# A change to a kernel

A Trainium2 kernel in raw Bass. Each change is traced through the code before it is run; then its result is given, and at the end why.

## The inputs

From the reference program:

~~~python
kernel_name = 'mk_macaron_d1_jaxref_r4_0ed17a'
~~~

The reference program's inputs, by name, type and shape:

~~~text
L0_attn_x: float32 [4, 1024, 512]
L0_attn_W_in: float32 [2048, 512]
L0_attn_conv_w: float32 [1024, 4]
L0_attn_conv_b: float32 [1024]
L0_attn_Wx: float32 [160, 1024]
L0_attn_dt_ln_w: float32 [128]
L0_attn_b_ln_w: float32 [16]
L0_attn_c_ln_w: float32 [16]
L0_attn_Wdt: float32 [1024, 128]
L0_attn_dt_bias: float32 [1024]
L0_attn_A: float32 [1024, 16]
L0_attn_D: float32 [1024]
L0_attn_Wout: float32 [512, 1024]
L0_ffn_gate_w: float32 [1408, 512]
L0_ffn_up_w: float32 [1408, 512]
L0_ffn_down_w: float32 [512, 1408]
L0_ffn_gate_s: float32 [1408]
L0_ffn_up_s: float32 [1408]
L0_ffn_down_s: float32 [512]
~~~

## The kernel

This version passes the check below. Parts that the changes do not touch are left out, as marked.

~~~python
from contextlib import ExitStack
import numpy as np
import concourse.bass as bass
from concourse import mybir
P = 128
TC = 512
NCH = 8
H = 512
NI = 8
N = 16
J = 11
R = 128
HALO = 3
SLOTS = 3
DWELL = 12.0
ISSUE, LAND = 0.42, 2.5
LATE = {"pe": 0.3, "act": 0.08, "dve": 0.08, "pool": 0.1}
SLACK = 0.3
PEF = 1.0
LAG = 3
CUT = 2
OPENING = (("ffn1", 0), ("prep_in", 0), ("dt0", 0), ("dt1", 0), ("gates", 0), ("dt2", 0), ("dt3", 0))
ROUND = (("ffn1",0),("dt1",1),("post",LAG),("dt2",1),("prep_in",0),("dt3",1),("ffn2",LAG),("dt0",0))
NT = 2
RANK = {"z": {}, "l": dict(pe=0, act=0, dve=0, pool=0, slack=SLACK), "c": dict(act=1, dve=1, pool=1, slack=SLACK),
        "m": dict(pe=1, act=1, dve=1, pool=1, slack=SLACK), "d": dict(act=2, dve=2, pool=2, slack=SLACK),
        "t": dict(pe=0, dve=3, act=3), "s": dict(act=4, dve=4, pool=4)}
GU, DN, WIN, WO = 0, 2 * J, 3 * J, 3 * J + 16
NPIECE = 3 * J + 16 + 8
EPS = 1e-5
F32 = mybir.dt.float32
F32R = mybir.dt.float32r
ALU = mybir.AluOpType
ACT = mybir.ActivationFunctionType
C_GS, C_US, C_DS, C_CW, C_CB, C_DTB, C_D, C_A = 0, 11, 22, 26, 58, 66, 74, 82
C_TLN = 210
NCONST = 211
class Counter:
    def __init__(self, handle):
        self.handle = handle
        self.n = 0
        self.own = None
    def up(self, by):
        self.n += by
        return (self, self.n)
def span(eng, n, block):
    if eng == "pe":
        return PEF * (0.107 if block else max(n / 2400.0, 0.107))
    if eng == "act":
        return 0.22 + n / 1200.0
    if eng == "dve":
        return 0.14 + n / 960.0
    return 0.13 + n / 455.0
class Thread:
    def __init__(self, rank, streams, counter, name, engines):
        self.rank = rank
        self.streams = streams
        self.c = {e: counter(f"{name}_{e}") for e in engines}
        for e in engines:
            self.c[e].own = e
    def put(self, eng, key, waits, fn, sem, time, table=None):
        waits = [w for w in waits if w is not None]
        self.streams.setdefault((eng, key), (self.rank, []))[1].append((waits, fn, sem, time, table))
    def op(self, eng, fn, *waits, n=TC, table=None):
        done = self.c[eng].up(1)
        self.put(eng, id(self), waits, fn, (self.c[eng], 1), span(eng, n, False), table)
        return done
    def matmul(self, fn, *waits, n=TC, block=False, last=False):
        done = self.c["pe"].up(1) if last else None
        self.put("pe", id(self), waits, fn, (self.c["pe"], 1) if last else None, span("pe", n, block))
        return done
    def dma(self, counter, out, in_, *waits):
        done = counter.up(16)
        size = 4
        for d in out.shape:
            size *= d
        self.put("sp", id(counter), waits, lambda e: e.dma_start(out, in_), (counter, 16), size / 370e3)
        return done
def merge(streams, start, begun=None):
# ... lines 80 to 89 left out
    while left:
        best = None
        for eng, those in by_engine.items():
            free = clock.get(eng, 0.0)
            for rank, k in those:
# ... lines 95 to 106 left out
                else:
# ... lines 108 to 111 left out
                    if best is None or cost < best[0]:
                        best = (cost, at, eng, k)
        assert best is not None, "the streams wait for each other"
        _, at, eng, k = best
        waits, fn, sem, time, tab = streams[k][1][heads[k]]
        heads[k] += 1
        left -= 1
        order.setdefault(eng, []).append((waits, fn, sem, at))
        if eng == "sp":
            clock[eng] = at + ISSUE
            dma[0] = max(dma[0], at + ISSUE) + time
            end = max(dma[0], at) + LAND
        else:
            if eng == "act" and tab:
# ... lines 126 to 128 left out
                table[0] = tab
            end = at + time
            clock[eng] = end
            end += LATE[eng]
        if sem is not None:
            c, by = sem
            c_now = reach.get((c, "now"), start.get(c, 0)) + by
# ... lines 136 to 139 left out
def play(eng, items, passed):
    for waits, fn, sem, _ in items:
        for counter, value in waits:
            if passed.get(counter, 0) < value:
                passed[counter] = value
                eng.wait_ge(counter.handle, value)
        ins = fn(eng)
        if sem is not None:
            ins.then_inc(sem[0].handle, sem[1])
def macaron(nc, x_in, wp_in, wx_in, wdt_in, const_in, lnw_in, ds_in, ident_in, out):
    ctx = ExitStack()
    with ctx:
        def sb(name, shape, dt=F32):
            return ctx.enter_context(nc.sbuf_tensor(name, shape, dt))
        counters = []
        def counter(name):
            counters.append(Counter(ctx.enter_context(nc.semaphore(name))))
            return counters[-1]
        def dram(name, shape, dt=F32):
            return nc.dram_tensor(name, shape, dt).ap()
# ... lines 160 to 164 left out
        sg_d = dram("sg_d", [NCH, NI, P, TC])
        dl_d = dram("dl_d", [NCH, NI, P, TC])
        du_d = dram("du_d", [NCH, NI, P, TC])
        b_d = dram("b_d", [NCH, N, TC])
        y_d = dram("y_d", [NCH * TC, NI * P])
        wring = sb("wring", [P, SLOTS, 2, 512], F32R)
        wxs = sb("wxs", [P, 2, NI, R + 2 * N], F32R)
        wdts = sb("wdts", [P, 2, NI * P], F32R)
        xnb = sb("xnb", [P, 4, H])
        xT = sb("xT", [P, 2, 4, TC], F32R)
        act = sb("act", [P, 2, J, TC], F32R)
        th = sb("th", [P, 2, TC])
        aa = sb("aa", [P, 3, TC])
        hd = sb("hd", [P, 3, TC])
        tb = sb("tb", [P, 8, TC])
        tsT = sb("tsT", [P, 2, TC], F32R)
        ssb = sb("ssb", [P, 4, R + 2 * N])
        ssq = sb("ssq", [P, 4, 3])
        rr = sb("rr", [P, 4, 3])
        bn = sb("bn", [P, 4, 32])
        bT = sb("bT", [P, P])
        st = sb("st", [P, 4, 6])
        mv = sb("mv", [P, 4, 2])
        ve = sb("ve", [P, 4])
        rs = sb("rs", [P, 4])
        nb = sb("nb", [P, 4])
        mhalf = sb("mhalf", [P, 12])
        hsave = sb("hsave", [P, NI, 4])
        cst = sb("cst", [P, NCONST])
        csh = sb("csh", [P, 11 + 11 + 4 + 40])
        lnw = sb("lnw", [P, 2 * N])
        ident = sb("ident", [P, P])
        losum = sb("losum", [P, WIN])
        lored = sb("lored", [P, 4])
        flag = sb("flag", [1, 1])
        spx = sb("spx", [P, 2, TC])
        spe = sb("spe", [P, 2, TC])
        spw = sb("spw", [P, 2, TC])
        dls = sb("dls", [P, 4, TC])
        dus = sb("dus", [P, 4, TC])
        bring = sb("bring", [P, 2, TC])
# ... lines 206 to 208 left out
        carry = sb("carry", [P, N, NI])
        cT = sb("cT", [P, 4, 4, N])
        pm = [ctx.enter_context(nc.psum_tensor(f"pm{i}", [P, 512], F32)) for i in range(6 - NT)]
        pa = [ctx.enter_context(nc.psum_tensor(f"pa{i}", [P, 512], F32)) for i in range(2)]
        pt = [ctx.enter_context(nc.psum_tensor(f"pt{i}", [P, 512], F32)) for i in range(NT)]
        streams = {}
        ENG = ("act", "dve", "pool", "pe")
        Z = Thread(RANK["z"], streams, counter, "z", ENG)
        M = Thread(RANK["m"], streams, counter, "m", ENG)
        L = Thread(RANK["l"], streams, counter, "l", ENG)
        D = Thread(RANK["d"], streams, counter, "d", ENG)
        S = Thread(RANK["s"], streams, counter, "s", ENG)
        T = Thread(RANK["t"], streams, counter, "t", ENG)
        C = Thread(RANK["c"], streams, counter, "c", ENG)
        threads = (Z, M, L, D, S, T, C)
        def ld(name, n=1):
            return [counter(f"{name}{i}") for i in range(n)]
        l_const, l_w, l_wst = ld("l_const"), ld("l_w", SLOTS), ld("l_wst", 4)
        l_xn, l_x, st_x, st_xn = ld("l_xn")[0], ld("l_x")[0], ld("st_x")[0], ld("st_xn")[0]
        st_u, st_g, st_dl, l_u = ld("st_u", 2), ld("st_g", 2), ld("st_dl")[0], ld("l_u", 5)
        st_b, l_y, l_g = ld("st_b")[0], ld("l_y", 2), ld("l_g", 6)
        l_dl, l_du, l_b, st_y = ld("l_dl", 4), ld("l_du", 4), ld("l_b", 2), ld("st_y", 2)
        l_ud, st_du = ld("l_ud")[0], ld("st_du")[0]
        stores = []
        def col(i, n=1):
            return cst[:, i:i + n]
        H_GS, H_US, H_DS, H_CW, H_CB = 0, 11, 22, 26, 58
        hc = lambda i: csh[:, i:i + 1]
        c0 = l_const[0]
        for dst, src in ((cst[:, :], const_in), (ident[:, :], ident_in),
                         (lnw[:, :], lnw_in.broadcast_to([P, 2 * N])), (dsb[:, :], ds_in.broadcast_to([P, H]))):
            t_const = Z.dma(c0, dst, src)
        t_half = Z.op("pool", lambda e: e.memset(mhalf[:, :], -0.5))
        t_bn0 = Z.op("pool", lambda e: e.memset(bn[:, :, :], 0.0))
        t_h1 = Z.op("dve", lambda e: e.tensor_scalar(csh[:, 0:11], col(C_GS, 11), 0.5, None, ALU.mult), t_const)
        Z.op("dve", lambda e: e.tensor_tensor(csh[:, 11:22], csh[:, 0:11], col(C_US, 11), ALU.mult), t_h1)
        t_dsb = Z.op("dve", lambda e: e.tensor_scalar(dsb[:, :], dsb[:, :], 0.5, None, ALU.mult))
        t_csh = Z.op("dve", lambda e: e.tensor_scalar(csh[:, 22:66], col(C_DS, 44), 0.5, None, ALU.mult))
        def stats(tt, t_x):
            t = L.op("dve", lambda e: e.bn_stats(st[:, tt, :], tb[:, 4 + tt, :]), t_x)
            return L.op("dve", lambda e: e.bn_aggr(mv[:, tt, :], st[:, tt, :]), t, n=16)
        def normalise(free, ln_out, s, c, t_mv):
            t = L.op("dve", lambda e: e.tensor_scalar(ve[:, :], mv[:, :, 1], EPS, None, ALU.add), t_mv, n=16)
            t = L.op("pool", lambda e: e.tensor_tensor(rs[:, :], ve[:, :], mhalf[:, 0:4], ALU.pow), t, t_half, n=900)
            t = L.op("dve", lambda e: e.scalar_tensor_tensor(
                nb[:, :], mv[:, :, 0], -1.0, rs[:, :], ALU.mult, ALU.mult), t, n=4)
            for tt in range(4):
                t_xn = L.op("act", lambda e, tt=tt: e.activation(
                    tb[:, tt, :], tb[:, 4 + tt, :], ACT.Identity, bias=nb[:, tt:tt + 1],
                    scale=rs[:, tt:tt + 1]), t, *free.get("tb0", ()))
            dst = xn_d[s][c * TC:(c + 1) * TC, :].rearrange("(t p) h -> p t h", p=P)
            ln_out[s, c] = L.dma(st_xn, dst, tb[:, 0:4, :], t_xn)
# ... lines 261 to 263 left out
        def pre_norm(free, ln_out, c):
            t = M.dma(l_x, tb[:, 4:8, :], x_in[c * TC:(c + 1) * TC, :].rearrange("(t p) h -> p t h", p=P),
                      *free.get("tb4", ()))
            for tt in range(4):
                t_mv = stats(tt, t)
            free["tb4"] = ()
            return normalise(free, ln_out, 0, c, t_mv)
        first_free, first_ln = {}, {}
        t_xn0 = pre_norm(first_free, first_ln, 0)
        l_wx, l_wd = ld("l_wx", 2), ld("l_wd")[0]
        def split_small():
            wxv = wxs[:, :, :, :].rearrange("p a k n -> p a (k n)")
# ... lines 276 to 293 left out
        def load_raw(n):
            r = raw_no[0] % 4
            raw_no[0] += 1
            return r, Z.dma(l_raw[r], sbuf[:, 0, r, :], wp_in[n], raw_free[r])
        def stage_checked(n, hi, r, t_raw, waits):
            t_hi = Z.op("act", lambda e: e.activation(hi, sbuf[:, 0, r, :], ACT.Copy), t_raw, *waits)
            raw_free[r] = check_tok[0] = Z.op("dve", lambda e: e.scalar_tensor_tensor(
                sbuf[:, 0, r, :], sbuf[:, 0, r, :], 1.0, hi.bitcast(F32),
                ALU.mult, ALU.not_equal, accum_out=losum[:, n:n + 1]), t_hi)
            t_s = piece_ready[n] = Z.dma(st_p[r], wsp[n, :, 0, :], hi.bitcast(F32), t_hi)
            return t_hi, (t_s, check_tok[0])
        def stage_whole(n, both, r, t_raw, waits):
            t_hi = Z.op("act", lambda e: e.activation(both[:, 0, :], sbuf[:, 0, r, :], ACT.Copy), t_raw, *waits)
            raw_free[r] = t_lo = Z.op("dve", lambda e: e.tensor_tensor(
                both[:, 1, :], sbuf[:, 0, r, :], both[:, 0, :], ALU.subtract), t_hi)
            t_s = piece_ready[n] = Z.dma(st_q[r], wsp[n], both.bitcast(F32), t_lo)
            return t_lo, (t_s,)
        def split_pieces(todo):
            raw = [load_raw(n) for n in todo[0:3]]
            for i, n in enumerate(todo):
                raw += [load_raw(n) for n in todo[i + 3:i + 4]]
                r, t_raw = raw[i]
                _, part_free[r] = stage_whole(n, parts[:, r, :, :].bitcast(F32R), r, t_raw, part_free[r])
        def work_out_flag():
            t = Z.op("dve", lambda e: e.tensor_reduce(lored[:, 0:1], losum[:, :], mybir.AxisListType.X, ALU.add),
                     check_tok[0], n=WIN)
            t = Z.op("dve", lambda e: e.tensor_scalar(lored[:, 1:2], lored[:, 0:1], 0.0, None, ALU.is_gt), t, n=1)
            t_one = Z.op("pool", lambda e: e.memset(lored[:, 2:3], 1.0), n=1)
            t = Z.matmul(lambda e: e.matmul(pt[0][0:1, 0:1], lored[:, 1:2], lored[:, 2:3], start=True, stop=True),
                         t, t_one, n=1, last=True)
            return Z.op("dve", lambda e: e.tensor_copy(flag[:, :], pt[0][0:1, 0:1]), t, n=1)
        begun = {}
        t_small = [None]
        def build(light, first=False):
# ... lines 328 to 359 left out
            def piece(n):
                k = ring_pos[1]
                assert plan[k][0] == n, (k, plan[k], n)
                while ring_pos[0] < min(k + SLOTS, len(plan)):
                    if ring_pos[0] >= SLOTS and ring_pos[0] - SLOTS >= k:
                        break
                    ring_load()
                ring_pos[1] += 1
                return (slot0 + k) % SLOTS, ring_tok[k]
            def release(slot, tok):
                t_slot_free[slot] += (tok,)
            bank_n = [begun.get("bank_n", 0)]
            bank_free = list(begun.get("bank_free", [()] * (6 - NT)))
            def bank():
                b = bank_n[0] % (6 - NT)
                bank_n[0] += 1
                return b, bank_free[b]
            PARTS = ((0, 0), (0, 1), (1, 0))
            HALF = ((0, 0), (0, 1))
            def mm(b, lhs, rhs, nk, n, waits, pairs=PARTS):
                total = len(pairs) * nk
                i = 0
                for pw, px in pairs:
                    for k in range(nk):
                        i += 1
                        f = lambda e, pw=pw, px=px, k=k, first=(i == 1), end=(i == total): e.matmul(
                            pm[b][:, 0:n], lhs(pw, k), rhs(px, k), start=first, stop=end)
                        t = M.matmul(f, *(waits if i == 1 else ()), n=n, last=(i == total))
                return t
            def turn(b, blocks, waits):
                for i, (dst, src) in enumerate(blocks):
                    f = lambda e, dst=dst, src=src: e.matmul(dst, src, ident[:, :], is_transpose=True,
                                                             start=True, stop=True)
                    w = tuple(waits) if i == 0 else ()
                    t = M.matmul(f, *w, block=True, last=(i == len(blocks) - 1))
                return t
            free = {}
            def freed(name):
                return free.get(name, ())
            def split(b_or_src, hi, lo, t_src, hi_eng="act", lo_eng="dve", waits=()):
                t_hi = M.op(hi_eng, lambda e: e.activation(hi, b_or_src, ACT.Copy), t_src, *waits)
                t_lo = M.op(lo_eng, lambda e: e.tensor_tensor(lo, b_or_src, hi, ALU.subtract), t_hi)
                return t_hi, t_lo
            def load_xn(s, c, ready):
                src = xn_d[s][c * TC:(c + 1) * TC, :].rearrange("(t p) h -> p t h", p=P)
                return M.dma(l_xn, xnb[:, :, :], src, *freed("xnb"), *ready)
            def make_xT(t_in, src=xnb):
                toks = []
                for k in range(4):
                    b, w = bank()
                    t = turn(b, [(pm[b][:, t * P:(t + 1) * P], src[:, t, k * P:(k + 1) * P])
                                 for t in range(4)], (t_in, *w))
                    t_hi, t_lo = split(pm[b][:, :], xT[:, 0, k, :], xT[:, 1, k, :], t, waits=freed("xT"))
                    bank_free[b] = (t_hi, t_lo)
                    toks += [t_hi, t_lo]
# ... lines 415 to 422 left out
            free.update(begun.get("free", first_free))
            def tail(nk, first_piece, scale, t_act, x_src, x_dst, s, c, last_out=False):
                if first:
                    t_x = None
                else:
                    t_x = M.dma(l_x, tb[:, 4:8, :], x_src[c * TC:(c + 1) * TC, :].rearrange("(t p) h -> p t h", p=P),
                                *freed("tb4"), *x_ready.get((id(x_src), c), ()))
                one = light and nk == J
                pairs = HALF if one else PARTS
                banks = [bank() for tt in range(4)]
                for k in range(nk):
                    half = k % 2 if one else 0
                    if half == 0:
                        slot, t_w = piece(first_piece + k)
                    for tt in range(4):
                        b, w = banks[tt]
                        for pw, px in pairs:
                            i, end = (pw, px) == (0, 0), (pw, px) == pairs[-1]
                            f = lambda e, b=b, pw=pw + half, px=px, k=k, tt=tt, slot=slot, start=(i and k == 0), stop=(end and k == nk - 1): e.matmul(
                                pm[b][:, :], act[:, px, k, tt * P:(tt + 1) * P], wring[:, slot, pw, :],
                                start=start, stop=stop)
                            ws = ((t_w, *t_act[k]) if i and tt == 0 else ()) + (tuple(w) if i and k == 0 else ())
                            last = end and (tt == 3 or k == nk - 1)
                            t = M.matmul(f, *ws, last=last)
                            if last and k == nk - 1:
                                banks[tt] = (b, t)
                    if half == 1 or not one or k == nk - 1:
                        release(slot, t)
                free["act"] = (t,)
                for tt in range(4):
                    b, t = banks[tt]
                    if scale is None:
                        t_o = M.op("dve", lambda e, b=b, tt=tt: e.tensor_tensor(
                            tb[:, tt, :], pm[b][:, :], dsb[:, :], ALU.mult), t, *freed("tb0"))
                        t_r = M.op("pool", lambda e, tt=tt: e.tensor_tensor(
                            tb[:, 4 + tt, :], tb[:, tt, :], tb[:, 4 + tt, :], ALU.add), t_o, t_x)
                    else:
                        t_r = t_o = M.op("dve", lambda e, b=b, tt=tt: e.scalar_tensor_tensor(
                            tb[:, 4 + tt, :], pm[b][:, :], scale, tb[:, 4 + tt, :], ALU.mult, ALU.add), t, t_x)
                    bank_free[b] = (t_o,)
                    if not last_out:
                        t_mv = stats(tt, t_r)
                if scale is None:
                    free["tb0"] = (t_r,)
                t_s = M.dma(st_x, x_dst[c * TC:(c + 1) * TC, :].rearrange("(t p) h -> p t h", p=P),
                            tb[:, 4:8, :], t_r)
                x_ready[id(x_dst), c] = (t_s,)
                free["tb4"] = (t_s,)
                if last_out:
                    stores.append(t_s)
                else:
                    t_xn = normalise(free, ln_out, s, c, t_mv)
                    if s == 1 and c == 0:
                        first_xn.append(t_xn)
            def ffn(one, c):
                s_in, s_out = (0, 1) if one else (2, None)
                if first:
                    t_xT = make_xT(t_xn0, tb)
                else:
                    t_xT = make_xT(xn_tok.pop((s_in, c)))
                    prefetch()
                a_tok = []
                for j in range(J):
                    r, q = j % 3, j % 2
                    slot, t_w = piece(GU + 2 * j)
                    b, w = bank()
                    t = gemm(b, slot, t_w, w, t_xT, 0 if light else None)
                    t_th = M.op("act", lambda e, b=b, q=q, j=j: e.activation(
                        th[:, q, :], pm[b][:, :], ACT.Tanh, scale=hc(H_GS + j)), t, *freed(("th", q)), table="tanh")
                    t_a = M.op("dve", lambda e, b=b, r=r, q=q: e.scalar_tensor_tensor(
                        aa[:, r, :], th[:, q, :], 1.0, pm[b][:, :], ALU.add, ALU.mult), t_th, *freed(("aa", r)))
                    free["th", q] = (t_a,)
                    bank_free[b] = (t_a,)
                    if not light:
                        slot, t_w = piece(GU + 2 * j + 1)
                    b, w = bank()
                    t = gemm(b, slot, t_w, w, t_xT, 1 if light else None)
                    t_h = M.op("dve", lambda e, b=b, r=r, j=j: e.scalar_tensor_tensor(
                        hd[:, r, :], aa[:, r, :], hc(H_US + j), pm[b][:, :], ALU.mult, ALU.mult),
                        t, t_a, *freed(("hd", r)))
                    bank_free[b] = (t_h,)
                    free["aa", r] = (t_h,)
                    t_hi, t_lo = split(hd[:, r, :], act[:, 0, j, :], act[:, 1, j, :], t_h, lo_eng="pool", waits=freed("act"))
                    free["hd", r] = (t_hi, t_lo)
                    a_tok.append((t_hi, t_lo))
                free["xT"] = (t,)
                if one:
                    tail(J, DN, None, a_tok, x_in, x2_d, 1, c)
                else:
                    tail(J, DN, None, a_tok, x3_d, out, None, c, last_out=True)
            def gemm(b, slot, t_w, w, t_xT, half=None):
                t = mm(b, lambda p, k: wring[:, slot, p if half is None else half, k * P:(k + 1) * P],
                       lambda p, k: xT[:, p, k, :], 4, TC, (t_w, *w, *t_xT), PARTS if half is None else HALF)
                if half != 0:
                    release(slot, t)
                return t
            scan_ready = {}
            post_ready = {}
            halves = {}
            def prep_in(c):
                even = c % 2 == 0
                src, t_in = (tb, first_xn[-1]) if c == 0 else (xnb, xn_tok.pop((1, c)))
                t_xT = make_xT(t_in, src)
                if c + 1 < NCH:
                    pre_norm(free, ln_out, c + 1)
                prefetch(0 if c == 0 else 1)
                u_tok, g_tok = [], []
                for i in range(NI):
                    r = i % 2
                    if c == 0 and light and i == NI - SLOTS + 1:
                        split_pieces(later)
                    slot, t_w = piece(WIN + i)
                    b, w = bank()
                    t = gemm(b, slot, t_w, w, t_xT)
                    cw = lambda k, i=i: hc(H_CW + 4 * i + k)
                    t_c = C.op("act", lambda e, b=b, r=r, i=i, cw=cw: e.activation(
                        aa[:, r, :], pm[b][:, :], ACT.Identity, bias=hc(H_CB + i), scale=cw(3)),
                        t, *freed(("aa", r)))
                    if even:
                        hs_tok[i] = C.op("dve", lambda e, b=b, i=i: e.tensor_copy(
                            hsave[:, i, 0:HALO], pm[b][:, TC - HALO:TC]), t_c, n=1)
                    for k in range(1, 4):
                        t_c = C.op("dve", lambda e, b=b, r=r, k=k, cw=cw: e.scalar_tensor_tensor(
                            aa[:, r, k:TC], pm[b][:, 0:TC - k], cw(3 - k), aa[:, r, k:TC], ALU.mult, ALU.add),
                            t_c)
                        if not even:
                            t_c = C.op("dve", lambda e, i=i, r=r, k=k, cw=cw: e.scalar_tensor_tensor(
                                aa[:, r, 0:k], hsave[:, i, HALO - k:HALO], cw(3 - k), aa[:, r, 0:k],
                                ALU.mult, ALU.add), t_c, hs_tok[i], n=1)
                    t_th = C.op("act", lambda e, b=b, r=r: e.activation(pm[b][:, :], aa[:, r, :], ACT.Tanh),
                                t_c, table="tanh")
                    t_u = C.op("dve", lambda e, b=b, r=r: e.scalar_tensor_tensor(
                        hd[:, r, :], pm[b][:, :], 1.0, aa[:, r, :], ALU.add, ALU.mult), t_th, *freed(("hd", r)))
                    free["aa", r] = (t_u,)
                    bank_free[b] = (t_u,)
                    t_hi = C.op("act", lambda e, r=r, i=i: e.activation(act[:, 0, i, :], hd[:, r, :], ACT.Copy),
                                t_u, *freed("act"))
                    t_lo = C.op("pool", lambda e, r=r, i=i: e.tensor_tensor(
                        act[:, 1, i, :], hd[:, r, :], act[:, 0, i, :], ALU.subtract), t_hi)
                    t_st = C.dma(st_u[r], u_d[c, i], hd[:, r, :], t_u)
                    u_tok.append(t_st)
                    free["hd", r] = (t_hi, t_lo, t_st)
                    if c and i < NI - 2:
                        g_tok.append(gate(c, i, t_xT))
# ... lines 567 to 572 left out
            def gates(c):
                for i in range(NI):
                    post_ready[c][1].append(gate(c, i, xT_tok[c]))
            xT_tok = {}
            def gate(c, i, t_xT):
                slot, t_w = piece(WIN + NI + i)
                b, w = bank()
                t = gemm(b, slot, t_w, w, t_xT)
                t_th = M.op("act", lambda e, b=b: e.activation(th[:, 1, :], pm[b][:, :], ACT.Tanh, scale=0.5),
                            t, *freed(("th", 1)), table="tanh")
                t_g = M.op("dve", lambda e, b=b: e.scalar_tensor_tensor(
                    hd[:, 2, :], th[:, 1, :], 1.0, pm[b][:, :], ALU.add, ALU.mult), t_th, *freed(("hd", 2)))
                free["th", 1] = (t_g,)
                bank_free[b] = (t_g,)
                t_st = M.dma(st_g[1], sg_d[c, i], hd[:, 2, :], t_g)
                free["hd", 2] = (t_st,)
                free["xT"] = (t,)
                return t_st
            def x_proj(c, t_hi, t_lo, late):
                for tt in range(4):
                    b, w = bank()
                    t = mm(b, lambda p, k, tt=tt: act[:, p, k, tt * P:(tt + 1) * P],
                           lambda p, k: wxs[:, p, k, :], NI, R + 2 * N, (*w, t_hi, t_lo, t_small[0]))
                    t_s = M.op("act", lambda e, b=b, tt=tt: e.activation(
                        ssb[:, tt, :], pm[b][:, 0:R + 2 * N], ACT.Copy), t, *freed("ssb"), n=160)
                    t_q = None
                    for a, (lo, hi_) in enumerate(((0, R), (R, R + N), (R + N, R + 2 * N))):
# ... lines 600 to 614 left out
                for tt in range(4):
# ... lines 616 to 620 left out
                    t_ct = L.op("dve", lambda e, tt=tt: e.scalar_tensor_tensor(
                        cT[:, c % 4, tt, :], ssb[:, tt, R + N:R + 2 * N], rr[:, tt, 2:3], lnw[:, N:2 * N],
                        ALU.mult, ALU.mult), *cT_free.get(c % 4, ()), n=N)
                free["rr"] = (t_ct,)
                halves[c] = (t_ct, post_ready[c][0])
                scan_ready[c] = [None] * NI, [None], t_ct
            tsT_tok = {}
            def dt0(c):
                t_ct, u_tok = halves[c]
                b, w = bank()
                t = turn(b, [(pm[b][:, tt * P:(tt + 1) * P], ssb[:, tt, 0:R]) for tt in range(4)],
                         (t_ct, *w))
                free["ssb"] = (t,)
                tsT_tok[c] = split(pm[b][:, :], tsT[:, 0, :], tsT[:, 1, :], t, waits=freed("tsT"))
                bank_free[b] = tsT_tok[c]
                b, w = bank()
                t = turn(b, [(pm[b][:, 0:P], bn[:, :, :].rearrange("p a b -> p (a b)"))], w)
                free["bn"] = (t,)
                t_bt = M.op("act", lambda e, b=b: e.activation(bT[:, :], pm[b][:, 0:P], ACT.Copy),
                            t, *freed("bT"), n=P)
                bank_free[b] = (t_bt,)
                for tt in range(4):
                    t_bs = M.dma(st_b, b_d[c, :, tt * P:(tt + 1) * P], bT[32 * tt:32 * tt + N, :], t_bt)
                free["bT"] = (t_bs,)
                scan_ready[c][1][0] = t_bs
                softplus(c, 0)
            def softplus(c, part):
                u_tok = halves[c][1]
                i0 = 2 * part
                for k in range(2):
# ... lines 651 to 654 left out
                    t_x = M.op("act", lambda e, b=b, k=k, i=i: e.activation(
                        spx[:, k, :], pm[b][:, :], ACT.Identity, bias=col(C_DTB + i)), t, *freed("spX"))
                    bank_free[b] = (t_x,)
                if part == 3:
                    free["tsT"] = (t,)
                n = 2 * TC
                t_e = D.op("act", lambda e: e.activation(spe[:, :, :], spx[:, :, :], ACT.Abs), t_x, *freed("spE"), n=n)
                t_e = D.op("act", lambda e: e.activation(spe[:, :, :], spe[:, :, :], ACT.Exp, scale=-1.0), t_e,
                           n=n, table="tanh")
                t_w = D.op("act", lambda e: e.activation(spw[:, :, :], spe[:, :, :], ACT.Identity, bias=1.0), t_e,
                           *freed("spW"), n=n)
                t_q = D.op("dve", lambda e: e.scalar_tensor_tensor(
                    spw[:, :, :], spw[:, :, :], 1.0, spe[:, :, :], ALU.subtract, ALU.subtract), t_w, n=n)
                t_l = D.op("act", lambda e: e.activation(spe[:, :, :], spe[:, :, :], ACT.Ln, bias=1.0), t_q,
                           n=n, table="ln")
                t_l = D.op("dve", lambda e: e.tensor_tensor(spe[:, :, :], spe[:, :, :], spw[:, :, :], ALU.subtract),
                           t_l, n=n)
                t_u = D.dma(l_ud, spw[:, :, :], u_d[c, i0:i0 + 2].rearrange("k p n -> p k n"),
                            u_tok[i0], u_tok[i0 + 1], t_l)
                t_d = D.op("dve", lambda e: e.scalar_tensor_tensor(
                    spx[:, :, :], spx[:, :, :], 0.0, spe[:, :, :], ALU.max, ALU.add), t_l, n=n)
                free["spE"] = (t_d,)
                t_du = D.op("pool", lambda e: e.tensor_tensor(spw[:, :, :], spx[:, :, :], spw[:, :, :], ALU.mult),
                            t_d, t_u, n=n)
                t_s1 = D.dma(st_dl, dl_d[c, i0:i0 + 2].rearrange("k p n -> p k n"), spx[:, :, :], t_d)
                t_s2 = D.dma(st_du, du_d[c, i0:i0 + 2].rearrange("k p n -> p k n"), spw[:, :, :], t_du)
                free["spX"] = (t_s1, t_du)
                free["spW"] = (t_s2,)
                for k in range(2):
                    scan_ready[c][0][i0 + k] = (t_s1, t_s2)
            def post(c):
                u_tok, g_tok = post_ready[c]
                y_tok = y_ready[c]
                a_tok = []
                ysb = xT[:, :, :, :].bitcast(F32)
                u_slot = [th[:, q, :] for q in range(2)] + [act[:, 0, k, :].bitcast(F32) for k in range(NI, J)]
                g_slot = [aa[:, q, :] for q in range(3)] + [act[:, 1, k, :].bitcast(F32) for k in range(NI, J)]
                u_free = [freed(("th", q)) for q in range(2)] + [freed("act")] * (J - NI)
                g_free = [freed(("aa", q)) for q in range(3)] + [freed("act")] * (J - NI)
                t_y = [M.dma(l_y[g], ysb[:, g, :, :], y_d[c * TC:(c + 1) * TC, g * 512:(g + 1) * 512].rearrange(
                    "(t p) n -> p t n", p=P), y_tok[g], *freed("xT")) for g in range(2)]
                for i in range(NI):
                    r, q, v = i % 3, i % 5, i % 6
                    t_u = M.dma(l_u[q], u_slot[q], u_d[c, i], u_tok[i], *u_free[q])
                    t_g = M.dma(l_g[v], g_slot[v], sg_d[c, i], g_tok[i], *g_free[v])
                    b, w = bank()
                    t = turn(b, [(pm[b][:, tt * P:(tt + 1) * P],
                                  ysb[:, i // 4, tt, (i % 4) * P:(i % 4 + 1) * P]) for tt in range(4)],
                             (t_y[i // 4], *w))
                    t_m = M.op("dve", lambda e, b=b, q=q, i=i: e.scalar_tensor_tensor(
                        pm[b][:, :], u_slot[q], col(C_D + i), pm[b][:, :], ALU.mult, ALU.add),
                        t, t_u)
                    u_free[q] = (t_m,)
                    t_h = M.op("dve", lambda e, b=b, r=r, v=v: e.tensor_tensor(
                        hd[:, r, :], pm[b][:, :], g_slot[v], ALU.mult), t_m, t_g, *freed(("hd", r)))
                    bank_free[b] = (t_h,)
                    g_free[v] = (t_h,)
                    t_hi, t_lo = split(hd[:, r, :], act[:, 0, i, :], act[:, 1, i, :], t_h, lo_eng="pool", waits=freed("act"))
                    free["hd", r] = (t_hi, t_lo)
                    a_tok.append((t_hi, t_lo))
                free["xT"] = (t,)
                for q in range(2):
                    free["th", q] = u_free[q]
                for q in range(3):
                    free["aa", q] = g_free[q]
                tail(NI, WO, 0.5, a_tok, x2_d, x3_d, 2, c)
            y_ready = {}
            sfree = {}
            bload = {}
            def sf(name):
                return sfree.get(name, ())
            cT_free = {}
            turn_no = [0]
            pt_no = [0]
            def scan(c):
                d_tok, (t_b,), t_ct = scan_ready[c]
                second = c % 2 == 1
                g0 = turn_no[0]
                dl_tok, du_tok, b_tok = {}, {}, {}
                def load_d(ig, k):
                    dl_tok[ig, k] = S.dma(l_dl[k], dls[:, k, :], dl_d[c, 4 * ig + k], d_tok[4 * ig + k][0],
                                          *sf(("dl", k)))
                def load_u(ig, k):
                    du_tok[ig, k] = S.dma(l_du[k], dus[:, k, :], du_d[c, 4 * ig + k], d_tok[4 * ig + k][1],
                                          *sf("du"))
                def load_b(g):
                    s2 = (g0 + g) % 2
                    b_tok[g] = S.dma(l_b[s2], bring[:, s2, :], b_d[c, g % N:g % N + 1, :].broadcast_to([P, TC]),
                                     t_b, *sf(("b", s2)))
                for k in range(4):
                    load_d(0, k)
                    load_u(0, k)
                load_b(0)
                for g in range(2 * N):
# ... lines 749 to 754 left out
                    for h in range(CUT):
                        t_p = S.op("pool", lambda e, s2=s2, s3=s3, h=h: e.tensor_tensor(
                            sbuf[:, s3, h * m:(h + 1) * m, :], dus[:, h * m:(h + 1) * m, :],
                            bring[:, s2:s2 + 1, :].broadcast_to([P, m, TC]), ALU.mult),
                            b_tok[g], *[du_tok[ig, k] for k in range(h * m, (h + 1) * m)], *sf(("sb", s3)), n=m * TC)
                        t_ps += [t_p] * m
                    sfree["b", s2] = (t_p,)
                    if n == N - 1:
                        sfree["du"] = (t_p,)
                        if ig == 0:
                            for k in range(4):
                                load_u(1, k)
                    for k in range(4):
                        i = 4 * ig + k
                        pb = k % 2
                        t_e = S.op("act", lambda e, k=k, i=i, pb=pb, n=n: e.activation(
                            pa[pb][:, :], dls[:, k, :], ACT.Exp, scale=col(C_A + i * N + n)),
                            dl_tok[ig, k], *sf(("pa", pb)), table="tanh")
                        if n == N - 1:
                            sfree["dl", k] = (t_e,)
                            if ig == 0:
                                load_d(1, k)
                        init = carry[:, n, i:i + 1] if second else 0.0
                        d = sbuf[:, s3, k, :]
                        t_sc = S.op("dve", lambda e, d=d, pb=pb, init=init: e.tensor_tensor_scan(
                            d, pa[pb][:, :], d, init, ALU.mult, ALU.add), t_e, t_ps[k],
                            *(sf("carry") if second else ()), n=2 * TC)
                        sfree["pa", pb] = (t_sc,)
                    t_c = None
                    if second:
                        sfree["carry_rd"] = (t_sc,)
                    else:
                        t_c = S.op("act", lambda e, s3=s3, ig=ig, n=n: e.activation(
                            carry[:, n, 4 * ig:4 * ig + 4], sbuf[:, s3, :, TC - 1], ACT.Copy),
                            t_sc, *sf("carry_rd"), n=4)
                        sfree["carry"] = (t_c,)
                    for tt in range(4):
                        pb = pt_no[0] % NT
                        pt_no[0] += 1
                        for k in range(4):
                            f = lambda e, tt=tt, k=k, s3=s3, pb=pb: e.matmul(
                                pt[pb][:, k * P:(k + 1) * P], sbuf[:, s3, k, tt * P:(tt + 1) * P], ident[:, :],
                                is_transpose=True, start=True, stop=True)
                            w = (t_sc, *sf(("pt", pb))) if k == 0 else ()
                            t_t = T.matmul(f, *w, block=True, last=(k == 3))
                        a = acc[:, tt, :]
                        if n == 0:
                            f = lambda e, tt=tt, a=a, c=c, pb=pb: e.activation(a, pt[pb][:, :], ACT.Copy,
                                                                               scale=cT[:, c % 4, tt, 0:1])
                            w = sf("acc")
                        else:
                            f = lambda e, tt=tt, a=a, c=c, pb=pb, n=n: e.scalar_tensor_tensor(
                                a, pt[pb][:, :], cT[:, c % 4, tt, n:n + 1], a, ALU.mult, ALU.add)
                            w = sf(("accw", ig, tt))
                        t_a = T.op("act" if n == 0 else "dve", f, t_t, t_ct, *w)
                        sfree["accw", ig, tt] = (t_a,)
                        sfree["pt", pb] = (t_a,)
                    sfree["sb", s3] = (t_t, t_c)
                    if n == N - 1:
                        t_s = T.dma(st_y[ig], y_d[c * TC:(c + 1) * TC, ig * 512:(ig + 1) * 512].rearrange(
                            "(t p) n -> p t n", p=P), acc[:, :, :], t_a)
                        sfree["acc"] = (t_s,)
                        y_ready.setdefault(c, []).append(t_s)
                cT_free[c % 4] = (t_a,)
                turn_no[0] += 2 * N
            hs_tok = [None] * NI
            xn_tok = {}
            if first:
                plan.extend((GU + 2 * j, "first") for j in range(J))
# ... lines 824 to 834 left out
            for c in range(NCH + LAG):
                m = [(k, c - lag) for k, lag in ROUND]
                order += [(kind, k) for kind, k in m if 0 <= k < NCH]
            order = [x for x in order if x not in OPENING]
            order[0:0] = OPENING[1 if light else 0:]
            for kind, c in order:
# ... lines 841 to 855 left out
                elif kind == "post":
                    plan.extend((n, "both") for n in range(WO, WO + 8))
            at = [0]
            KIND = dict(ffn1=0, prep_in=1, ffn2=2)
            want = [(KIND[k], c) for k, c in order if k in KIND and (k, c) != ("prep_in", 0)]
            def prefetch(step=1):
                at[0] += step
                if at[0] < len(want) and want[at[0]] in ln_out:
                    xn_tok[want[at[0]]] = load_xn(*want[at[0]], (ln_out[want[at[0]]],))
            def need_xn(key):
                if key not in xn_tok:
                    xn_tok[key] = load_xn(*key, (ln_out[key],))
# ... lines 868 to 925 left out
        def _(e):
            run(e, "sp")
        @block.scalar
        def _(e):
            run(e, "act")
        @block.vector
        def _(e):
            run(e, "dve")
        @block.gpsimd
        def _(e):
            run(e, "pool")
        @block.tensor
        def _(e):
            run(e, "pe")
def _cols(v, n):
    return np.ascontiguousarray(np.asarray(v).reshape(n, P).T)
def _pieces(w, rows, kk):
    return np.asarray(w).reshape(rows, P, kk, P).transpose(0, 3, 2, 1).reshape(rows, P, kk * P)
def kernel(**inputs):
# ... lines 945 to 966 left out
    args = [nc.dram_tensor(k, v.shape, mybir.dt.from_np(v.dtype), kind="ExternalInput").ap()
            for k, v in arrays.items()]
    out = nc.dram_tensor("out", [NCH * TC, H], F32, kind="ExternalOutput").ap()
# ... lines 970 to 973 left out
~~~

## The check

Each version is built for the chip and then run in the instruction-level simulator with its race detector on. The run must end, and the outputs must be finite and agree with the reference within bounds. A version can fail by a data race, a semaphore race, a deadlock, NaN or inf, wrong values, a read of memory that it has not written, or a refusal by the build. The simulator fills memory that was never written with NaN and refuses most reads of bytes that still belong to an earlier tile. The race detector takes semaphore waits and drains, with what follows from them, as order. Queue order serves between TensorE's matmuls and transposes, except in the row-tile case below; on another engine it does not order a compute instruction's write after an earlier compute instruction's read, whatever the distance. It also counts as data races, when nothing orders them, two engines on one PSUM bank and 32-partition quadrant, reads included; two matmuls from different row tiles of one tiling mode into one bank and quadrant; and two Pool instructions in which different Q7 cores both read or both write the same 16 partitions, the cores being counted from each operand's start partition. A wait on an engine's compute instruction covers its earlier compute instructions. Most reads of SBUF or PSUM bytes last written under another tensor's name are refused, padding included.

## Change 1, to the kernel above

~~~diff
--- before.py
+++ after.py
@@ -15,6 +15,7 @@
 DWELL = 12.0
 ISSUE, LAND = 0.42, 2.5
 LATE = {"pe": 0.3, "act": 0.08, "dve": 0.08, "pool": 0.1}
+SHARED = (8,)
 SLACK = 0.3
 PEF = 1.0
 LAG = 3
@@ -24,7 +25,7 @@
 NT = 2
 RANK = {"z": {}, "l": dict(pe=0, act=0, dve=0, pool=0, slack=SLACK), "c": dict(act=1, dve=1, pool=1, slack=SLACK),
         "m": dict(pe=1, act=1, dve=1, pool=1, slack=SLACK), "d": dict(act=2, dve=2, pool=2, slack=SLACK),
-        "t": dict(pe=0, dve=3, act=3), "s": dict(act=4, dve=4, pool=4)}
+        "t": dict(pe=0, dve=3, act=3, pool=3), "s": dict(act=4, dve=4, pool=4)}
 GU, DN, WIN, WO = 0, 2 * J, 3 * J, 3 * J + 16
 NPIECE = 3 * J + 16 + 8
 EPS = 1e-5
@@ -174,7 +175,8 @@
         xT = sb("xT", [P, 2, 4, TC], F32R)
         act = sb("act", [P, 2, J, TC], F32R)
         th = sb("th", [P, 2, TC])
-        aa = sb("aa", [P, 3, TC])
+        aa = sb("aa", [P, 2, TC])
+        tmp = sb("tmp", [P, 1, TC])
         hd = sb("hd", [P, 3, TC])
         tb = sb("tb", [P, 8, TC])
         tsT = sb("tsT", [P, 2, TC], F32R)
@@ -190,6 +192,7 @@
         nb = sb("nb", [P, 4])
         mhalf = sb("mhalf", [P, 12])
         hsave = sb("hsave", [P, NI, 4])
+        hfix = sb("hfix", [P, NI, 8])
         cst = sb("cst", [P, NCONST])
         csh = sb("csh", [P, 11 + 11 + 4 + 40])
         lnw = sb("lnw", [P, 2 * N])
@@ -226,7 +229,7 @@
         l_const, l_w, l_wst = ld("l_const"), ld("l_w", SLOTS), ld("l_wst", 4)
         l_xn, l_x, st_x, st_xn = ld("l_xn")[0], ld("l_x")[0], ld("st_x")[0], ld("st_xn")[0]
         st_u, st_g, st_dl, l_u = ld("st_u", 2), ld("st_g", 2), ld("st_dl")[0], ld("l_u", 5)
-        st_b, l_y, l_g = ld("st_b")[0], ld("l_y", 2), ld("l_g", 6)
+        st_b, l_y, l_g = ld("st_b")[0], ld("l_y", 2), ld("l_g", 5)
         l_dl, l_du, l_b, st_y = ld("l_dl", 4), ld("l_du", 4), ld("l_b", 2), ld("st_y", 2)
         l_ud, st_du = ld("l_ud")[0], ld("st_du")[0]
         stores = []
@@ -489,19 +492,19 @@
                     t = gemm(b, slot, t_w, w, t_xT, 0 if light else None)
                     t_th = M.op("act", lambda e, b=b, q=q, j=j: e.activation(
                         th[:, q, :], pm[b][:, :], ACT.Tanh, scale=hc(H_GS + j)), t, *freed(("th", q)), table="tanh")
-                    t_a = M.op("dve", lambda e, b=b, r=r, q=q: e.scalar_tensor_tensor(
-                        aa[:, r, :], th[:, q, :], 1.0, pm[b][:, :], ALU.add, ALU.mult), t_th, *freed(("aa", r)))
+                    t_a = M.op("dve", lambda e, b=b, q=q: e.scalar_tensor_tensor(
+                        aa[:, q, :], th[:, q, :], 1.0, pm[b][:, :], ALU.add, ALU.mult), t_th, *freed(("aa", q)))
                     free["th", q] = (t_a,)
                     bank_free[b] = (t_a,)
                     if not light:
                         slot, t_w = piece(GU + 2 * j + 1)
                     b, w = bank()
                     t = gemm(b, slot, t_w, w, t_xT, 1 if light else None)
-                    t_h = M.op("dve", lambda e, b=b, r=r, j=j: e.scalar_tensor_tensor(
-                        hd[:, r, :], aa[:, r, :], hc(H_US + j), pm[b][:, :], ALU.mult, ALU.mult),
+                    t_h = M.op("dve", lambda e, b=b, r=r, q=q, j=j: e.scalar_tensor_tensor(
+                        hd[:, r, :], aa[:, q, :], hc(H_US + j), pm[b][:, :], ALU.mult, ALU.mult),
                         t, t_a, *freed(("hd", r)))
                     bank_free[b] = (t_h,)
-                    free["aa", r] = (t_h,)
+                    free["aa", q] = (t_h,)
                     t_hi, t_lo = split(hd[:, r, :], act[:, 0, j, :], act[:, 1, j, :], t_h, lo_eng="pool", waits=freed("act"))
                     free["hd", r] = (t_hi, t_lo)
                     a_tok.append((t_hi, t_lo))
@@ -527,6 +530,18 @@
                     pre_norm(free, ln_out, c + 1)
                 prefetch(0 if c == 0 else 1)
                 u_tok, g_tok = [], []
+                if not even:
+                    cw4 = csh[:, H_CW:H_CW + 4 * NI].rearrange("p (i k) -> p i k", k=4)
+                    at = {3: 0, 2: 4, 1: 6}
+                    for k in (3, 2, 1):
+                        t_fix = C.op("pool", lambda e, k=k: e.tensor_tensor(
+                            hfix[:, :, at[k]:at[k] + k], hsave[:, :, HALO - k:HALO],
+                            cw4[:, :, 3 - k:4 - k].broadcast_to([P, NI, k]), ALU.mult),
+                            *(hs_tok if k == 3 else ()), *freed("hfix"), n=8)
+                    for k in (2, 1):
+                        t_fix = C.op("pool", lambda e, k=k: e.tensor_tensor(
+                            hfix[:, :, 0:k], hfix[:, :, 0:k], hfix[:, :, at[k]:at[k] + k], ALU.add), t_fix, n=8)
+                    free["hsave"] = (t_fix,)
                 for i in range(NI):
                     r = i % 2
                     if c == 0 and light and i == NI - SLOTS + 1:
@@ -540,15 +555,15 @@
                         t, *freed(("aa", r)))
                     if even:
                         hs_tok[i] = C.op("dve", lambda e, b=b, i=i: e.tensor_copy(
-                            hsave[:, i, 0:HALO], pm[b][:, TC - HALO:TC]), t_c, n=1)
+                            hsave[:, i, 0:HALO], pm[b][:, TC - HALO:TC]), t_c, *freed("hsave"), n=1)
+                    else:
+                        t_c = C.op("dve", lambda e, i=i, r=r: e.tensor_tensor(
+                            aa[:, r, 0:HALO], aa[:, r, 0:HALO], hfix[:, i, 0:HALO], ALU.add), t_c, t_fix, n=1)
+                        free["hfix"] = (t_c,)
                     for k in range(1, 4):
                         t_c = C.op("dve", lambda e, b=b, r=r, k=k, cw=cw: e.scalar_tensor_tensor(
                             aa[:, r, k:TC], pm[b][:, 0:TC - k], cw(3 - k), aa[:, r, k:TC], ALU.mult, ALU.add),
                             t_c)
-                        if not even:
-                            t_c = C.op("dve", lambda e, i=i, r=r, k=k, cw=cw: e.scalar_tensor_tensor(
-                                aa[:, r, 0:k], hsave[:, i, HALO - k:HALO], cw(3 - k), aa[:, r, 0:k],
-                                ALU.mult, ALU.add), t_c, hs_tok[i], n=1)
                     t_th = C.op("act", lambda e, b=b, r=r: e.activation(pm[b][:, :], aa[:, r, :], ACT.Tanh),
                                 t_c, table="tanh")
                     t_u = C.op("dve", lambda e, b=b, r=r: e.scalar_tensor_tensor(
@@ -667,7 +682,7 @@
                     spw[:, :, :], spw[:, :, :], 1.0, spe[:, :, :], ALU.subtract, ALU.subtract), t_w, n=n)
                 t_l = D.op("act", lambda e: e.activation(spe[:, :, :], spe[:, :, :], ACT.Ln, bias=1.0), t_q,
                            n=n, table="ln")
-                t_l = D.op("dve", lambda e: e.tensor_tensor(spe[:, :, :], spe[:, :, :], spw[:, :, :], ALU.subtract),
+                t_l = D.op("pool", lambda e: e.tensor_tensor(spe[:, :, :], spe[:, :, :], spw[:, :, :], ALU.subtract),
                            t_l, n=n)
                 t_u = D.dma(l_ud, spw[:, :, :], u_d[c, i0:i0 + 2].rearrange("k p n -> p k n"),
                             u_tok[i0], u_tok[i0 + 1], t_l)
@@ -688,13 +703,13 @@
                 a_tok = []
                 ysb = xT[:, :, :, :].bitcast(F32)
                 u_slot = [th[:, q, :] for q in range(2)] + [act[:, 0, k, :].bitcast(F32) for k in range(NI, J)]
-                g_slot = [aa[:, q, :] for q in range(3)] + [act[:, 1, k, :].bitcast(F32) for k in range(NI, J)]
+                g_slot = [aa[:, q, :] for q in range(2)] + [act[:, 1, k, :].bitcast(F32) for k in range(NI, J)]
                 u_free = [freed(("th", q)) for q in range(2)] + [freed("act")] * (J - NI)
-                g_free = [freed(("aa", q)) for q in range(3)] + [freed("act")] * (J - NI)
+                g_free = [freed(("aa", q)) for q in range(2)] + [freed("act")] * (J - NI)
                 t_y = [M.dma(l_y[g], ysb[:, g, :, :], y_d[c * TC:(c + 1) * TC, g * 512:(g + 1) * 512].rearrange(
                     "(t p) n -> p t n", p=P), y_tok[g], *freed("xT")) for g in range(2)]
                 for i in range(NI):
-                    r, q, v = i % 3, i % 5, i % 6
+                    r, q, v = i % 3, i % 5, i % 5
                     t_u = M.dma(l_u[q], u_slot[q], u_d[c, i], u_tok[i], *u_free[q])
                     t_g = M.dma(l_g[v], g_slot[v], sg_d[c, i], g_tok[i], *g_free[v])
                     b, w = bank()
@@ -715,7 +730,7 @@
                 free["xT"] = (t,)
                 for q in range(2):
                     free["th", q] = u_free[q]
-                for q in range(3):
+                for q in range(2):
                     free["aa", q] = g_free[q]
                 tail(NI, WO, 0.5, a_tok, x2_d, x3_d, 2, c)
             y_ready = {}
@@ -806,9 +821,17 @@
                             f = lambda e, tt=tt, a=a, c=c, pb=pb, n=n: e.scalar_tensor_tensor(
                                 a, pt[pb][:, :], cT[:, c % 4, tt, n:n + 1], a, ALU.mult, ALU.add)
                             w = sf(("accw", ig, tt))
-                        t_a = T.op("act" if n == 0 else "dve", f, t_t, t_ct, *w)
+                        if n in SHARED:
+                            t_s = T.op("act", lambda e, tt=tt, c=c, pb=pb, n=n: e.activation(
+                                tmp[:, 0, :], pt[pb][:, :], ACT.Copy, scale=cT[:, c % 4, tt, n:n + 1]),
+                                t_t, t_ct, *sf("tmp"))
+                            t_a = T.op("pool", lambda e, a=a: e.tensor_tensor(a, a, tmp[:, 0, :], ALU.add), t_s, *w)
+                            sfree["tmp"] = (t_a,)
+                            sfree["pt", pb] = (t_s,)
+                        else:
+                            t_s = t_a = T.op("act" if n == 0 else "dve", f, t_t, t_ct, *w)
+                            sfree["pt", pb] = (t_a,)
                         sfree["accw", ig, tt] = (t_a,)
-                        sfree["pt", pb] = (t_a,)
                     sfree["sb", s3] = (t_t, t_c)
                     if n == N - 1:
                         t_s = T.dma(st_y[ig], y_d[c * TC:(c + 1) * TC, ig * 512:(ig + 1) * 512].rearrange(
~~~

### Trace

**Step 1. The hunks in order.**
- `SHARED = (8,)`: a set of values of n inside scan.
- `RANK["t"]` gains `pool=3`, thread T's rank on Pool.
- `aa` shrinks from [P,3,TC] to [P,2,TC]. New `tmp` is [P,1,TC] and new `hfix` is [P,NI,8], all in SBUF.
- `l_g` drops from 6 semaphores to 5.
- ffn: `aa` is indexed by q = j%2 instead of r = j%3, with its keys.
- prep_in: on odd chunks five Pool instructions build `hfix`; one DVE add per i replaces three DVE halo instructions; the `hsave` write waits on `freed("hsave")`.
- softplus: the subtraction `spe - spw` moves from DVE to Pool.
- post: `g_slot` and `g_free` hold 2 + 3 entries, v = i%5, and the hand-back loop is `range(2)`.
- scan: at n = 8 ACT writes `tmp` from `pt[pb]`, and Pool adds it into `acc`.

**Step 2. T on Pool.** Does T have a Pool counter? `T = Thread(RANK["t"], streams, counter, "t", ENG)` and ENG contains "pool", so yes. `LATE` and `span` also cover Pool. Merge is partly left out. Each wait names a token returned by an earlier emission, and each stream keeps its own order, so the emission order itself satisfies every wait. No cycle arises from the printed lines.

**Step 3. Space.** `aa` loses 2048 B, `tmp` adds 2048 B and `hfix` adds 8·8·4 = 256 B, so growth is 256 B. Printed tensors `wring` to `bring` come to 175916 B per partition before the change. `carry` and `cT` add 1536. The declarations of `sbuf`, `acc` and `dsb` are left out. Their uses suggest 8192 for `acc` and 2048 for `dsb`, and 24576 for `sbuf` if it has three slots. That gives 212268, then 212524 after the change, against about 208 KiB usable by the Trainium skill's SBUF page. Rounding the small tensors to 32 B adds about 212, giving 212736. This fits, but closely, and the slot count is inferred.

**Step 4. ffn with two aa slots.** j=0 writes aa[0], j=1 aa[1], j=2 aa[0] again. Is j=0's reader done by then? `t_a` waits `*freed(("aa", q))`, which is j=0's `t_h` from `free["aa", q] = (t_h,)`. At j=10, q=0 waits for j=8's. `hd` keeps r. The reader takes `aa[:, q, :]` with q bound as a default and waits `t_a`. This holds. prep_in already uses only r = i%2, under the same keys.

**Step 5. post.** i=0,1 use aa[0], aa[1]; i=2,3,4 use act[:,1,8..10]; i=5,6 return to aa, and i=7 to act[:,1,8]. The load for i=5 waits `g_free[0]`, which is i=0's `t_h`. That instruction waited `t_g`, so both the slot reuse and the shared semaphore `l_g[0]` are ordered. Across chunks, slots 2 to 4 start from `freed("act")`, a tail matmul that waits the split tokens, which wait `t_h`. The hand-back gives aa[0] and aa[1] the tokens of i=5 and i=6. The printed lines leave no index 2 into `aa`; left-out lines cannot be checked.

**Step 6. hfix values.** For k=3, hfix[0:3] = hsave[0:3]·cw(0). For k=2, hfix[4:6] = hsave[1:3]·cw(1). For k=1, hfix[6:7] = hsave[2:3]·cw(2). The sums then add [4:6] into [0:2] and [6:7] into [0:1]. The removed code added hsave[3-k:3]·cw(3-k) into aa[0:k]: position 0 gets three terms, position 1 two and position 2 one. They match; only fp32 rounding order differs. `cw4` covers csh[26:58], which is `H_CW + 4*i + k`. Columns 3 and 7 of `hfix` are neither written nor read.

**Step 7. hfix ordering.** Can Pool read `hsave` early? The k=3 product waits all eight `hs_tok`, set by the preceding even chunk, and the later products sit behind that wait in the same stream. Consecutive Pool instructions are not a barrier between Q7 cores, as the skill's GPSIMD page warns. The first sum waits the last product's token, which covers the earlier ones, and the second sum waits the first; all operands start at partition 0. Who orders the `csh` write before Pool's read? `hs_tok` waits `t_c`, an ACT instruction reading csh through `scale=cw(3)`, so Pool follows whatever orders that read.

**Step 8. Reuse of hsave and hfix.** Chunk 2 overwrites `hsave` under `*freed("hsave")`, the last Pool sum of chunk 1. Chunk 3 overwrites `hfix` under `freed("hfix")`, chunk 1's i=7 DVE add, which covers i=0..6. The DVE add waits `t_c` and `t_fix`; the k=1 step then waits that add. The removed halo instructions waited `hs_tok`; now `t_fix` carries it.

**Step 9. Names.** `at = {3: 0, 2: 4, 1: 6}` in prep_in shares a name with build's `at = [0]`. Does prefetch break? Prefetch is defined in build and closes over build's list; prep_in's is its own local. The lambdas run later, but the dictionary never changes and k is bound. Six lines of prep_in are left out.

**Step 10. softplus.** Pool's subtraction waits `t_l`, ACT's Ln, which waited DVE's `t_q`, the writer of `spw`. Thus both inputs are ready. The DMA into `spw` waits the Pool token, so it cannot overwrite Pool's read. `t_d` on DVE waits it too, and `free["spE"] = (t_d,)` protects the next Abs. Both operands are SBUF fp32, legal for Pool.

**Step 11. scan at n = 8.** For tt=0, ACT waits `t_t`, `t_ct` and `sf("tmp")`, then reads PSUM and writes `tmp`. Pool touches only SBUF, as the skill's PSUM page requires, and waits `t_s` plus n=7's `accw`. For tt=1, ACT waits tt=0's Pool add before rewriting the single `tmp`. The bank is released by ACT's `t_s`; the next transposes into that bank wait it. At n=9 DVE waits `accw`, now Pool's token.

**Step 12. End of scan.** At n=15 `t_a` is DVE's again, so the `acc` store covers it and, through n=9, Pool's adds. `cT_free` holds that DVE token: ACT's n=8 read of `cT` precedes Pool's add, which precedes n=9. The `t_s` name is reassigned by the store after its last use. ACT's per-partition `scale=cT[...]` has the same operand form as n=0. `tmp` is fully written before its first read.

**Step 13. Forecast.** No fault follows from the printed lines. The riskiest new access is Pool's in-place add into `acc` fed through the single `tmp`; `sfree["tmp"] = (t_a,)` and `sfree["accw", ig, tt] = (t_a,)` close it. The residual doubt is the narrow SBUF margin and the left-out lines. The forecast is a pass.

Verdict before the run: it passes the check (chance of passing: 88 in 100).

### Result

The version passed the check. It also gave the right result on a Trainium2 chip.

## Why change 1 passed

A near version failed with a data race:

~~~text
RaceCondition: Single-core race (core 0)
READ(hfix) without proper synchronization with prior op WRITE(hfix) which is Pool instruction #35, but this READ is only synchronized with Pool instructions through #32.
Prior Instruction I-34645 :  PL TensorTensor wait:S[c_dve]>=36 out=[dt.float32@hfix_set:[[64, 128], [8, 8], [1, 3]]] in=[dt.float32@hsave_set:[[32, 128], [4, 8], [1, 3]], dt.float32@csh_set+26:[[66, 128], [4, 8], [0, 3]]] op=AluOpType.mult  update:S[c_pool]++1
[cut]
~~~

From that version to this one:

~~~diff
--- before.py
+++ after.py
@@ -535,5 +535,5 @@
                     at = {3: 0, 2: 4, 1: 6}
                     for k in (3, 2, 1):
-                        C.op("pool", lambda e, k=k: e.tensor_tensor(
+                        t_fix = C.op("pool", lambda e, k=k: e.tensor_tensor(
                             hfix[:, :, at[k]:at[k] + k], hsave[:, :, HALO - k:HALO],
                             cw4[:, :, 3 - k:4 - k].broadcast_to([P, NI, k]), ALU.mult),
@@ -541,5 +541,5 @@
                     for k in (2, 1):
                         t_fix = C.op("pool", lambda e, k=k: e.tensor_tensor(
-                            hfix[:, :, 0:k], hfix[:, :, 0:k], hfix[:, :, at[k]:at[k] + k], ALU.add), n=8)
+                            hfix[:, :, 0:k], hfix[:, :, 0:k], hfix[:, :, at[k]:at[k] + k], ALU.add), t_fix, n=8)
                     free["hsave"] = (t_fix,)
                 for i in range(NI):
@@ -558,6 +558,7 @@
                             hsave[:, i, 0:HALO], pm[b][:, TC - HALO:TC]), t_c, *freed("hsave"), n=1)
                     else:
-                        free["hfix"] = (C.op("dve", lambda e, i=i, r=r: e.tensor_tensor(
-                            aa[:, r, 0:HALO], aa[:, r, 0:HALO], hfix[:, i, 0:HALO], ALU.add), t_c, t_fix, n=1),)
+                        t_c = C.op("dve", lambda e, i=i, r=r: e.tensor_tensor(
+                            aa[:, r, 0:HALO], aa[:, r, 0:HALO], hfix[:, i, 0:HALO], ALU.add), t_c, t_fix, n=1)
+                        free["hfix"] = (t_c,)
                     for k in range(1, 4):
                         t_c = C.op("dve", lambda e, b=b, r=r, k=k, cw=cw: e.scalar_tensor_tensor(
~~~

The place most easily broken is the five-instruction Pool chain that builds `hfix`. The first sum reads `hfix[:, :, 0:k]` and `hfix[:, :, at[k]:at[k] + k]`, which the products just before it wrote on the same engine. In this version each product sets `t_fix` and each sum carries `t_fix, n=8`, so the first sum waits for the last product, which covers the earlier ones, and the second waits for the first.

The near version dropped both: its products bound no token and its sums waited on nothing. It also left the DVE add out of `t_c`, so the k=1 step, which rereads `aa`, did not wait for that add; the message names `hfix`, so this gap is not the one reported. Its message names a Pool product as the unsynchronised writer. The output `[1, 3]` makes it the k=3 product, and `S[c_dve]>=36` fits the last `hs_tok` of chunk 0: five DVE operations per i, so 7·5 + 1 = 36. The reader is cut. Only the two sums and the DVE add read `hfix`, and the DVE add carries `t_fix`, the last sum's token; that leaves a sum, likely the first.

The rule is in the message and the check: Pool queue order does not order this read after the write. The Trainium skill's GPSIMD page asks for a semaphore wait where a different core wrote the partitions. Here all operands start at partition 0, so that cross-core hazard is not shown, and no chip result of the near version is given.

The trace in hindsight. Step 7 decided it: it asked whether consecutive Pool instructions order the sums after the products, and closed that with the tokens the near version lacks. Recounts agree: 175916 + 1536 + 8192 + 2048 + 24576 = 212268, then 212524 with `hfix`, and 212736 with rounding, a little under about 208 KiB.

Step 3 rested on an inferred `sbuf` slot count and unseen declarations; the pass settles that the version fits, not the exact total. Step 2 rested partly on left-out lines of merge, step 5 on left-out users of `aa`, step 9 on six left-out lines of prep_in. Step 7 left the order of `csh` to unseen lines. The simulator pass settles these for the check; the correct chip result is separate evidence.

To carry over. When work moves to Pool as a chain that rereads its own output, check that each reading instruction comes behind a wait or an explicit drain that covers the last instruction that wrote what it reads, since the check does not take Pool queue order for it.
